# A change to a kernel

A Trainium2 kernel in raw Bass. Each change is traced through the code before it is run; then its result is given, and at the end why.

## The inputs

From the reference program:

~~~python
kernel_name = 'mk_conv_attn_hybrid_d2_conv_nhwc768_r4_fec9df'
~~~

The reference program's inputs, by name, type and shape:

~~~text
x: float32 [4, 16, 16, 192]
L0_conv_gate_w: float32 [8, 192]
L0_conv_fc1_w: float32 [8, 512, 192]
L0_conv_fc1_b: float32 [8, 512]
L0_conv_fc2_w: float32 [8, 192, 512]
L0_conv_fc2_b: float32 [8, 192]
L0_conv_w1_w: float32 [512, 192]
L0_conv_w1_b: float32 [512]
L0_conv_w3_w: float32 [512, 192]
L0_conv_w3_b: float32 [512]
L0_conv_w2_w: float32 [192, 512]
L0_conv_w2_b: float32 [192]
L1_attn_w_qkv: float32 [576, 192]
L1_attn_w_out: float32 [192, 192]
L1_attn_b_out: float32 [192]
L1_ffn_w_gate: float32 [192, 16]
L1_ffn_expert_bias: float32 [16]
L1_ffn_wg: float32 [16, 192, 384]
L1_ffn_wu: float32 [16, 192, 384]
L1_ffn_wd: float32 [16, 384, 192]
L1_ffn_swg: float32 [192, 384]
L1_ffn_swu: float32 [192, 384]
L1_ffn_swd: float32 [384, 192]
~~~

## The kernel

This version passes the check below. Parts that the changes do not touch are left out, as marked.

~~~python
from contextlib import ExitStack
import numpy as np
import concourse.bass as bass
from concourse import mybir
ALU = mybir.AluOpType
ACT = mybir.ActivationFunctionType
AXX = mybir.AxisListType.X
F32 = mybir.dt.float32
F32R = mybir.dt.float32r
I32 = mybir.dt.int32
U32 = mybir.dt.uint32
P = 128
IMAGES, TOKENS_IMG = 4, 256
T = IMAGES * TOKENS_IMG
NT = T // P
C = 192
CH = 96
NCH = C // CH
# ... lines 19 to 22 left out
HC = HEADS // HPC
QKC = 2 * HC
HALF = T // 2
TOPK = 2
E0, I0 = 8, 512
E1, I1 = 16, 384
NB0 = TOPK * T // P + E0 - 1
NB1 = TOPK * T // P + E1 - 1
EMPTY_ROW = 8192
C_IDENT = 0
# ... lines 33 to 42 left out
def constants():
# ... lines 44 to 53 left out
    c[:, C_BLK:C_BLK + NB1 + 1] = P * np.arange(NB1 + 1)[None, :]
    e = np.arange(E1)
    c[:E1, C_SUBT:C_SUBT + NT * E1] = np.tile(e[:, None] < e[None, :], (1, NT))
    c[:, C_SUM:C_SUM + HPC] = n[:, None] == n[None, 0:HPC] * HG + D
    c[:, C_LOW] = -1.0 * (n % HG >= D)
    return c
# ... lines 60 to 66 stand in the diff
        self.gap_exp = sem(f"L{n}_gap_exp")
        self.before_ready = sem(f"L{n}_before_ready")
# ... lines 69 to 73 left out
        self.expert_ready = sem(f"L{n}_expert_ready")
        self.in_blk_ready = sem(f"L{n}_in_blk_ready")
# ... lines 76 to 90 stand in the diff
        self.up_ps = sem(f"L{n}_up_ps")
        self.gate_act = sem(f"L{n}_gate_act")
        self.hid_ready = sem(f"L{n}_hid_ready")
        self.hid_t_ps = sem(f"L{n}_hid_t_ps")
        self.hid_t_ready = sem(f"L{n}_hid_t_ready")
        self.y_ps = sem(f"L{n}_y_ps")
# ... lines 97 to 103 stand in the diff
            return ctx.enter_context(nc.sbuf_tensor(name, shape, dt))
        def sem(name):
            return ctx.enter_context(nc.semaphore(name))
        bank = ctx.enter_context(nc.psum_tensor("bank", [P, 8, 512], F32))
        xn_rows = [nc.dram_tensor(f"xn_rows{l}", [T, C], F32).ap() for l in range(2)]
        y_rows = [nc.dram_tensor(f"y_rows{l}", [TOPK * T, C], F32).ap() for l in range(2)]
        def by_tile(ap):
            return ap.rearrange("(j p) c -> p j c", p=P)
        const = sb("const", [P, C_ALL])
        ident = const[:, C_IDENT:C_IDENT + P]
# ... lines 114 to 121 left out
        ones = sb("ones", [P, P])
        with nc.sbuf_tensor("w_first", [P, E1 * NCH * 2 * I1], F32) as w_first:
# ... lines 124 to 160 left out
        def w_parts(k, c, m):
            o = NCH * QKC * P + k * C if c is None else (k * QKC + c) * P
            return w_high[:, o:o + m], w_low[:, o:o + m]
        w_second = sb("w_second", [P, E1 * (I1 // P) * C])
        fc2 = w_second[:, 0:E0 * (I0 // P) * C]
# ... lines 166 to 172 stand in the diff
            with nc.sbuf_tensor("xn_low", [P, NCH, T], F32R) as xn_low:
                pass
        at_place = sb("at_place", [P, TOPK * NT, P], F32R)
        in_blk = sb("in_blk", [P, TOPK * NT, NB1 + 1], F32R)
        eq_blk = sb("eq_blk", [P, TOPK * NT, NB1 + 1])
        TABLES = TOPK * NT * (P + 2 * (NB1 + 1))
        sb("behind_tables", [P, 4096 - TABLES])
        def scratch_at(o, *dims):
            n = int(np.prod(dims))
            ap = scratch[:, o:o + n]
            return ap.rearrange("p (a b) -> p a b", a=dims[0]) if len(dims) == 2 else ap.rearrange(
                "p (a b c) -> p a b c", a=dims[0], b=dims[1])
        x_tok = sb("x_tok", [P, NT, C])
# ... lines 186 to 197 left out
        tok_stats = sb("tok_stats", [P, NT, 6])
        tok_mv = sb("tok_mv", [P, NT, 2])
# ... lines 200 to 206 stand in the diff
        top8 = sb("top8", [P, NT, 8])
        top8i = sb("top8i", [P, NT, 8], U32)
        choice = sb("choice", [P, NT, TOPK])
        gap = sb("gap", [P, NT])
        gap_e = sb("gap_e", [P, NT])
# ... lines 212 to 219 stand in the diff
        count_i = sb("count_i", [E1, 1], I32)
        count_i2 = sb("count_i2", [E1, 1], I32)
# ... lines 222 to 228 stand in the diff
        slot_j = sb("slot_j", [P, 2, TOPK * NT], I32)
        slot_f = sb("slot_f", [P, 2, TOPK * NT])
        empty = sb("empty", [P, NB1 + 1])
        slot_row = sb("slot_row", [P, NB1 + 1], I32)
        slot_tok = sb("slot_tok", [P, NB1 + 1], I32)
        rows = [sb(f"rows{i}", [P, C]) for i in range(2)]
# ... lines 235 to 237 left out
        hid_t = sb("hid_t", [P, I0])
# ... lines 239 to 241 left out
        def y_back_at(ap, tiles):
# ... lines 243 to 250 stand in the diff
        o_inv = sb("o_inv", [P, 2, HPC])
        o_inv_wide = act_h[:, 0:2 * P].rearrange("p (a g d) -> p a g d", a=2, g=HPC)
        q_high = [act_h, hid_t]
        e1 = [scratch_at(1024 * i, 4, TOKENS_IMG) for i in range(3)]
        p2_t = [scratch_at(3072, 4, TOKENS_IMG),
                xn_t_room[:, 0, :].rearrange("p (a b) -> p a b", a=4),
                g_room[:].rearrange("p a (b c) -> p (a b) c", b=2)]
        s_const, s_gate0, s_sh0, s_fc1, s_fc2 = (sem(n) for n in (
# ... lines 259 to 262 left out
        s_qkvw, w_high_ready, w_low_ready, xn_low_ready = (
# ... lines 264 to 270 stand in the diff
        var_ready, std_ready = sem("var_ready"), sem("std_ready")
# ... lines 272 to 277 left out
        for l, (E, NB, I) in enumerate(((E0, NB0, I0), (E1, NB1, I1))):
            layers.append(Layer(l, E, NB, I, (hid0, hid1)[l], sem))
        L0, L1 = layers
# ... lines 281 to 290 left out
        def chained(eng, s):
            n = [0]
            def step(ins):
                n[0] += 1
                ins.then_inc(s, 1)
            def join():
                eng.wait_ge(s, n[0])
            def go(ins):
                step(ins)
                join()
# ... lines 301 to 310 left out
        SUMS_AT = TOKENS_IMG
# ... lines 312 to 331 stand in the diff
                sp.dma_start(x_t[:, k], d["x_t"][:, k]).then_inc(s_x[k], 16)
            sp.dma_start(const[:, 0:C_TRI], d["const"][:, 0:C_TRI]).then_inc(s_const, 16)
            sp.dma_start(gate_w[0][:], d["gate0"]).then_inc(s_gate0, 16)
            sp.dma_start(w13, d["w13"]).then_inc(s_w13, 16)
# ... lines 336 to 347 stand in the diff
            sp.dma_start(wqkv[:, NCH * QKC * P:], d["wv"].rearrange("p k c -> p (k c)")).then_inc(s_qkvw, 16)
            sp.dma_start(gate_w[1][0:CH], d["gate1"]).then_inc(s_gate1, 16)
# ... lines 350 to 370 stand in the diff
                sp.dma_start(wg_up[:, e], d["gate_up"][:, e]).then_inc(s_w1a, 16)
            sp.wait_ge(xn_tok_ready, 2 * NT)
# ... lines 373 to 382 stand in the diff
            pool.wait_ge(L.slots_ready, 1)
            pool.wait_ge(xn_stored, 16 * (L.l + 1))
            def gather(b):
                pool.indirect_dma_start(
                    rows[b % 2][:], None, xn_rows[L.l],
                    bass.IndirectOffsetOnAxis(slot_tok[:, b:b + 1].bitcast(U32), 0),
                    bounds_check=T - 1, oob_is_err=False).then_inc(L.rows_in[b % 2], 16)
            def scatter(b):
                pool.wait_ge(L.y_ready, b + 1)
                pool.indirect_dma_start(
                    y_rows[L.l], bass.IndirectOffsetOnAxis(slot_row[:, b:b + 1].bitcast(U32), 0), y[b % 2][:], None,
                    bounds_check=TOPK * T - 1, oob_is_err=False).then_inc(L.scattered[b % 2], 16)
# ... lines 395 to 399 left out
            for b in range(L.NB):
                scatter(b)
                if b + AHEAD <= L.NB:
                    pool.wait_ge(L.rows_t_ps, b + AHEAD - 1)
# ... lines 404 to 410 stand in the diff
            for n, (ap, v) in enumerate(fills):
# ... lines 412 to 417 stand in the diff
                if c:
                    pool.wait_ge(spread_ps, c)
                nc.gpsimd.tensor_copy(o_inv_wide.rearrange("p a g d -> p (a g) d"),
                                      bc(o_inv[:].rearrange("p a g -> p (a g)"), 2, [P, 2 * HPC, HG])
                                      ).then_inc(wide_ready, 1)
            pool_blocks(pool, L1)
        def tp_bank(which, n):
            return 6 + n % 2 if which == 0 else (1, 2, 6, 7)[n] if which == 1 else (1, 2, 0, 7)[n]
        def act_norm_transposes(act, which, pairs):
            for n in pairs:
                act.wait_ge(tp_ps, which * (NT // 2) + n + 1)
                src = bank[:, tp_bank(which, n), :]
                if which == 0:
                    ins = nc.scalar.copy(xn_tok[:, 2 * n:2 * n + 2, :],
                                         src[:, 0:2 * C].rearrange("p (j c) -> p j c", c=C))
                else:
                    ins = nc.scalar.copy((xn_high if which == 1 else xn_t)[0:CH, :, 2 * n * P:(2 * n + 2) * P],
                                         src[0:CH].rearrange("p (k t) -> p k t", k=NCH))
                ins.then_inc(tp_out, 1)
        def act_std(act, which, half):
            act.wait_ge(var_ready, 2 * which + half)
            tiles = tok_rstd[:, half * NT // 2:(half + 1) * NT // 2]
            nc.scalar.sqrt(tiles, tiles).then_inc(std_ready, 1)
        def act_shared(act, L, s):
            ic = s % L.IC
            act.wait_ge(L.sh_a_ps, s + 1)
            if s >= 2:
                act.wait_ge(L.sh_h_ready, s - 1)
# ... lines 446 to 451 left out
        def act_rows(act, L, b):
            act.wait_ge(L.rows_t_ps, b + 1)
            nc.scalar.copy(rows_t[0:CH], bank[0:CH, 0, 0:NCH * P].rearrange("p (k t) -> p k t", k=NCH)
                           ).then_inc(L.rows_t_ready, 1)
        def act_block(act, L, b):
# ... lines 457 to 459 left out
            else:
                if not isinstance(b, int) or b > 0:
# ... lines 462 to 468 stand in the diff
                act.wait_ge(s_qkvw, 32)
                nc.scalar.copy(w_high, wqkv).then_inc(w_high_ready, 1)
            with act.Fori(0, (L.NB - 1) // 2) as i:
# ... lines 472 to 476 left out
        def _(act):
            act.wait_ge(var_ready, 1)
            nc.scalar.sqrt(grp_rstd[:], grp_rstd[:]).then_inc(std_ready, 1)
            for s in range(2 * L0.IC):
                act_shared(act, L0, s)
                if s == 0:
                    act_norm_transposes(act, 0, range(NT // 2))
# ... lines 484 to 490 stand in the diff
            for n in range(2 * QKC):
                c, half = n % QKC, n // QKC
                if n == SECOND_HALF:
                    act_norm_transposes(act, 1, (2, 3))
# ... lines 495 to 534 left out
            act_norm_transposes(act, 2, (0, 1))
            act_std(act, 2, 1)
            act_shared(act, L1, 0)
            act_norm_transposes(act, 2, (2, 3))
            for s in range(1, 2 * L1.IC):
                act_shared(act, L1, s)
# ... lines 541 to 546 stand in the diff
            step, join, go = chained(dve, dve_c)
            for k in range(NCH):
                dve.wait_ge(s_x[k], 16)
                for img in range(IMAGES):
                    step(v.bn_stats(chan_stats[:, k * IMAGES + img, :],
# ... lines 552 to 559 left out
            v.tensor_tensor(chan_dev[:], chan_dev[:], chan_mv[:, :, 1], ALU.add).then_inc(dev_ready, 1)
# ... lines 561 to 565 left out
            for img in range(IMAGES):
                for k in range(NCH):
                    n = k * IMAGES + img
                    span = slice(img * TOKENS_IMG, (img + 1) * TOKENS_IMG)
                    v.tensor_scalar(xn_t[0:CH, k, span], x_t[:, k, span], grp_mean[:, n:n + 1],
                                    grp_rstd[:, n:n + 1], ALU.subtract, ALU.mult).then_inc(xn_t_ready, 1)
            def route(L, stage):
                E, NBP = L.E, L.NB + 1
                if stage == "top2":
# ... lines 575 to 593 left out
                    for n, back in enumerate((1, 2, 4)):
                        dst = scan[:, n + 1, SCAN_PAD:, 0:E] if n < 2 else before[:, 1:, 0:E]
                        ins = v.tensor_tensor(dst, scan[:, n, SCAN_PAD:, 0:E],
                                              scan[:, n, SCAN_PAD - back:SCAN_PAD - back + NT, 0:E], ALU.add)
                        if n < 2:
                            go(ins)
                    ins.then_inc(L.before_ready, 1)
                elif stage == "weights":
                    dve.wait_ge(L.gap_exp, 1)
# ... lines 603 to 614 stand in the diff
                    go(v.tensor_scalar(count_i2[0:E], count_i[0:E], 7, 7, ALU.arith_shift_right,
                                       ALU.arith_shift_left))
                    go(v.tensor_copy(padded[0:E], count_i2[0:E]))
                    v.tensor_scalar(padded_b[0:E], ones[0:E, :], padded[0:E, 0:1], None, ALU.mult
                                    ).then_inc(L.pads_ready, 1)
                elif stage == "ended":
# ... lines 621 to 633 left out
                elif stage == "expert":
                    dve.wait_ge(L.expert_ps, 1)
                    for g, size in enumerate(L.sizes):
                        v.tensor_scalar(blk_weights[:, g, 0:NBP], bank[0:1, 3, 264:264 + NBP], float(E - 1),
                                        float(size), ALU.min, ALU.mult).then_inc(L.expert_ready, 1)
# ... lines 639 to 644 left out
                elif stage == "places":
                    n = TOPK * NT
                    v.tensor_tensor(at_place[:], bc(iota, 1, [P, n, P]), bc(slot_f[:, 0, :], 2, [P, n, P]),
                                    ALU.is_equal).then_inc(L.at_place_ready, 1)
                elif stage == "slots":
                    dve.wait_ge(L.slots_ps, 1)
                    row = bank[:, 6, 0:NBP]
                    go(v.tensor_scalar(empty[:, 0:NBP], row, 0.0, float(EMPTY_ROW + 1), ALU.is_equal, ALU.mult))
# ... lines 653 to 663 stand in the diff
                dve.wait_ge(L.sh_g_ready, s + 1)
                if L.l and half:
                    dve.wait_ge(xn_stored, 32)
                    dve.wait_ge(tp_ps, NT // 2 * 3)
                dst = L.hid[half][ic]
                if L.l == 0:
                    ins = v.scalar_tensor_tensor(dst, bank[:, 1 + s % 2, :], b13[:, 1, ic:ic + 1],
                                                 g_sh[s % 2][:], ALU.add, ALU.mult)
# ... lines 672 to 697 stand in the diff
                    q = slice(q * qkv_size // 4, (q + 1) * qkv_size // 4)
# ... lines 699 to 703 left out
            def product(L, b):
                dve.wait_ge(L.up_ps, b + 1)
                dve.wait_ge(L.gate_act, b + 1)
                v.tensor_tensor(act_h[:, 0:I1], bank[:, 6, 0:I1], act_g[:], ALU.mult).then_inc(L.hid_ready, 1)
            def result(L, b, u, turn):
# ... lines 709 to 727 stand in the diff
                        b = i * 2 + (u + 3)
                        hid_copy(L, b - 1)
                        if L.l:
                            product(L, b)
                        result(L, b - 1, u, i + 1)
                hid_copy(L, L.NB - 1)
                result(L, L.NB - 1, (L.NB - 1) % 2, (L.NB - 1) // 2)
            def ln_stats(half):
                tiles = range(half * NT // 2, (half + 1) * NT // 2)
                for j in tiles:
                    step(v.bn_stats(tok_stats[:, j, :], x_tok[:, j, :]))
                join()
                for j in tiles:
                    step(v.bn_aggr(tok_mv[:, j, :], tok_stats[:, j, :]))
                join()
                t = slice(tiles[0], tiles[-1] + 1)
                v.tensor_scalar(tok_rstd[:, t], tok_mv[:, t, 1], 1e-5, None, ALU.add).then_inc(var_ready, 1)
            def ln_rows(which, half):
                tiles = range(half * NT // 2, (half + 1) * NT // 2)
                t = slice(tiles[0], tiles[-1] + 1)
                dve.wait_ge(std_ready, 2 * which + half)
                go(v.reciprocal(tok_rstd[:, t], tok_rstd[:, t]))
                for j in tiles:
                    v.tensor_scalar(xn_tok[:, j, :], x_tok[:, j, :], tok_mv[:, j, 0:1], tok_rstd[:, j:j + 1],
                                    ALU.subtract, ALU.mult).then_inc(xn_tok_ready, 1)
            def stage(L, s):
                if isinstance(s, int):
                    shared(L, s)
                else:
                    route(L, s)
# ... lines 758 to 777 stand in the diff
                    xn_low_parts((2, 3))
                span = slice(half * HALF, (half + 1) * HALF)
                dve.wait_ge(high_ready, n + 1)
                if c < HC:
                    ins = v.scalar_tensor_tensor(q_parts[:, c, span], q_high[n % 2][:], minus_low,
                                                 bank[:, n % 6, :], ALU.mult, ALU.add)
# ... lines 784 to 841 left out
            ln_rows(2, 0)
            out_norm(N_CHUNKS - 1)
            residual(IMAGES - 1)
            ln_stats(1)
# ... lines 846 to 858 stand in the diff
                return slice(j * P, (j + 1) * P)
            def route(L, stage):
                E, NBP = L.E, L.NB + 1
                if stage == "count":
                    pe.wait_ge(L.before_ready, 1)
                    pe.matmul(bank[0:E, 3, 256:257], before[:, NT, 0:E], ones[:, 0:1],
                              start=True, stop=True).then_inc(L.count_ps, 1)
                elif stage == "rank":
                    pe.wait_ge(L.pads_ready, 1)
                    pe.wait_ge(s_tables, 16)
                    pe.wait_ge(tp_out, NT // 2)
                    dst = bank[:, 7, 0:NT * E].rearrange("p (j e) -> p j e", e=E)
                    subt = const[0:E, C_SUBT:C_SUBT + NT * E1].rearrange("p (j e) -> p j e", e=E1)[:, :, 0:E]
                    pe.matmul(dst, tri, scan[:, 0, SCAN_PAD:, 0:E], start=True, stop=False)
                    pe.matmul(dst, ones[:], before[:, 0:NT, 0:E], start=False, stop=False)
                    pe.matmul(dst, padded_b[0:E, :], subt, start=False, stop=True)
                    pe.matmul(bank[0:E, 3, 260:261], subt[:, 0, :], padded[0:E, :], start=True, stop=False)
                    pe.matmul(bank[0:E, 3, 260:261], ident[0:E, 0:E], padded[0:E, :], start=False, stop=True
                              ).then_inc(L.rank_ps, 1)
                elif stage == "expert":
                    pe.wait_ge(L.ended_ready, 1)
                    pe.matmul(bank[0:1, 3, 264:264 + NBP], ones[0:E, 0:1], ended[0:E, 0:NBP],
                              start=True, stop=True).then_inc(L.expert_ps, 1)
                elif stage == "slots":
                    n = TOPK * NT
                    pe.wait_ge(L.in_blk_ready, 1)
                    pe.wait_ge(L.at_place_ready, 1)
                    dst = bank[:, 6, 0:NBP]
                    for m in range(n):
# ... lines 888 to 900 stand in the diff
                    kr = rows_k if k == 1 else CH
# ... lines 902 to 905 left out
            def shared(L, s, g):
                half, ic = s // L.IC, s % L.IC
                w = w13 if L.l == 0 else sh1
                bk, done = ((4, L.sh_a_ps), (1, L.sh_c_ps))[g]
                if s >= 2:
                    pe.wait_ge(L.sh_g_ready if g == 0 else L.sh_h_ready, s - 1)
                for k in range(NCH):
                    ins = pe.matmul(bank[:, bk + s % 2, :], w[:, k, g, ic * P:(ic + 1) * P],
                                    xn_t[0:CH, k, half * HALF:(half + 1) * HALF],
                                    start=(k == 0), stop=(k == NCH - 1))
                ins.then_inc(done, 1)
            def out_tile(L, j):
                w = w2 if L.l == 0 else sh1d[:]
                half = j // (NT // 2)
# ... lines 920 to 938 stand in the diff
                    ins = pe.transpose(bank[0:CH, 0, tile(k)], rows[u][:, k * CH:(k + 1) * CH], ident)
                ins.then_inc(L.rows_t_ps, 1)
            def weights(L, b, g):
                tensor, size = (w_first, w_second)[g], L.sizes[g]
                start = pe.value_load(blk_weights[0:1, g, bass.ds(b, 1)], min_val=0, max_val=(L.E - 1) * size)
                def part(rows, o, n):
                    return tensor[0:rows, o:o + (L.E - 1) * size + n][:, bass.ds(start, n)]
                return part
            def first(L, b, w):
                pe.wait_ge(L.rows_t_ready, b + 1)
                if L.l == 0:
                    for k in range(NCH):
                        kr = CH + k
                        ins = pe.matmul(bank[:, 5, :], rows_t[0:kr, k, :], w(kr, k * I0, I0),
                                        start=(k == 0), stop=(k == NCH - 1))
                    ins.then_inc(L.first_ps, 1)
                else:
                    for g, done in enumerate((L.first_ps, L.up_ps)):
                        for k in range(NCH):
                            ins = pe.matmul(bank[:, 5 + g, 0:I1], rows_t[0:CH, k, :], w(CH, (k * 2 + g) * I1, I1),
                                            start=(k == 0), stop=(k == NCH - 1))
                        ins.then_inc(done, 1)
# ... lines 961 to 965 left out
            def second(L, b, w, first_block=False):
                pe.wait_ge(L.hid_t_ready, b + 1)
                if not first_block:
                    pe.wait_ge(L.y_ready, b)
                for ic in range(L.IC):
                    ins = pe.matmul(bank[:, 1, 0:C], hid_t[:, tile(ic)],
                                    w(P, ic * C, C),
# ... lines 973 to 982 stand in the diff
                    pe.wait_ge(s_fc1, 32)
                    pe.wait_ge(s_fc2, 16)
# ... lines 985 to 991 stand in the diff
                rows_transpose(L, 2, 0, 1)
                second(L, 0, weights(L, 0, 1), True)
                hid_transpose(L, 1)
                first(L, 2, weights(L, 2, 0))
                rows_transpose(L, 3, 1, 1)
                second(L, 1, weights(L, 1, 1))
                with pe.Fori(0, (L.NB - 3) // 2) as i:
                    w1 = weights(L, i * 2 + 3, 0)
                    for u in range(2):
                        b = i * 2 + (u + 3)
                        hid_transpose(L, b - 1)
                        first(L, b, w1)
                        w2 = weights(L, b - 1, 1)
                        rows_transpose(L, b + 1, u, i + 2)
                        if u == 0:
                            w1 = weights(L, b + 1, 0)
                        second(L, b - 1, w2)
                hid_transpose(L, L.NB - 1)
                second(L, L.NB - 1, weights(L, L.NB - 1, 1))
# ... lines 1011 to 1018 left out
            def stage(L, s):
                if isinstance(s, tuple):
                    if L.l == 0 and s == (0, 0):
                        pe.wait_ge(s_w13, 32)
# ... lines 1023 to 1028 stand in the diff
                        if j % 2 == 0:
                            pe.wait_ge(xn_t_ready, NCH * (j // 2 + 1))
                        logits(L, j)
                elif s == "rows":
                    for n in range(NT // 2):
                        if n >= 2:
                            pe.wait_ge(tp_out, n - 1)
                        for m in range(2):
                            for k in range(NCH):
                                ins = pe.transpose(bank[:, tp_bank(0, n), (m * NCH + k) * CH:(m * NCH + k + 1) * CH],
                                                   xn_t[0:CH, k, tile(2 * n + m)], ident[0:CH, 0:CH])
                        ins.then_inc(tp_ps, 1)
                else:
                    route(L, s)
# ... lines 1043 to 1050 stand in the diff
                    for k in range(NCH):
                        for m in range(2):
# ... lines 1053 to 1065 stand in the diff
                for k in range(NCH):
                    w, x = w_parts(k, c, P), [a[0:CH, k, half * HALF:(half + 1) * HALF] for a in (xn_high, xn_low)]
# ... lines 1068 to 1085 left out
            pe.wait_ge(parts_ready, 2 * QKC)
# ... lines 1087 to 1173 left out
            for j in range(NT // 2):
                logits(L1, j)
            pe.wait_ge(x_new, IMAGES)
            norm_transposes(2, 1)
            shared(L1, 1, 0)
            pe.wait_ge(tp_out, NT // 2 * 3)
            for j in range(NT // 2, NT):
# ... lines 1181 to 1191 stand in the diff
    from concourse.bass_utils import run_bass_kernel_spmd
    a = {k: np.asarray(v) for k, v in inputs.items()}
    def chunks(w):
        return w.reshape(NCH, CH, -1).transpose(1, 0, 2)
    x = a["x"].reshape(T, C)
    qkv = a["L1_attn_w_qkv"].reshape(3, HEADS, D, C)
# ... lines 1198 to 1201 left out
    arrays = {
        "x": x,
        "x_t": chunks(x.T),
        "const": constants(),
        "gate0": chunks(a["L0_conv_gate_w"].T),
# ... lines 1207 to 1214 stand in the diff
        .reshape(P, -1),
        "wqk": chunks(qk.reshape(-1, C).T).reshape(CH, NCH, QKC, P),
        "wv": chunks(a["L1_attn_w_qkv"][2 * C:].T),
        "wo": wo.reshape(HC, P, C).transpose(1, 0, 2),
        "gate1": chunks(a["L1_ffn_w_gate"]),
        "bias1": a["L1_ffn_expert_bias"].reshape(1, E1),
# ... lines 1221 to 1234 left out
~~~

## The check

Each version is built for the chip and then run in the instruction-level simulator with its race detector on. The run must end, and the outputs must be finite and agree with the reference within bounds. A version can fail by a data race, a semaphore race, a deadlock, NaN or inf, wrong values, a read of memory that it has not written, or a refusal by the build. The simulator fills memory that was never written with NaN and refuses most reads of bytes that still belong to an earlier tile.

## Change 1, to the kernel above

~~~diff
--- before.py
+++ after.py
@@ -60,7 +60,7 @@
 class Layer:
     def __init__(self, n, experts, blocks, inner, hid, sem):
         self.l, self.E, self.NB, self.I, self.IC, self.hid = n, experts, blocks, inner, inner // P, hid
-        self.sizes = (NCH * (n + 1) * inner, self.IC * C)
+        self.sizes = (NCH * (n + 1) * inner, self.IC * C) + (() if n else (C,))
         self.rows_in = [sem(f"L{n}_rows_in{i}") for i in range(2)]
         self.logits_ps = sem(f"L{n}_logits_ps")
         self.gap_ready = sem(f"L{n}_gap_ready")
@@ -76,15 +76,10 @@
         self.at_place_ready = sem(f"L{n}_at_place_ready")
         self.slots_ps = sem(f"L{n}_slots_ps")
         self.slots_ready = sem(f"L{n}_slots_ready")
-        self.comb_ready = sem(f"L{n}_comb_ready")
-        self.comb_ps = sem(f"L{n}_comb_ps")
-        self.comb_out = sem(f"L{n}_comb_out")
         self.sh_a_ps = sem(f"L{n}_sh_a_ps")
         self.sh_c_ps = sem(f"L{n}_sh_c_ps")
         self.sh_g_ready = sem(f"L{n}_sh_g_ready")
         self.sh_h_ready = sem(f"L{n}_sh_h_ready")
-        self.sh_y_ps = sem(f"L{n}_sh_y_ps")
-        self.sh_y_ready = sem(f"L{n}_sh_y_ready")
         self.rows_t_ps = sem(f"L{n}_rows_t_ps")
         self.rows_t_ready = sem(f"L{n}_rows_t_ready")
         self.first_ps = sem(f"L{n}_first_ps")
@@ -97,7 +92,9 @@
         self.y_ready = sem(f"L{n}_y_ready")
         self.scattered = [sem(f"L{n}_scattered{i}") for i in range(2)]
         self.y_in = [sem(f"L{n}_y_in{i}") for i in range(4)]
-        self.merged = sem(f"L{n}_merged")
+        self.diag_ready = sem(f"L{n}_diag_ready")
+        self.sum_ps = sem(f"L{n}_sum_ps")
+        self.sum_ready = sem(f"L{n}_sum_ready")
 def build(nc, d, out):
     with ExitStack() as ctx:
         def sb(name, shape, dt=F32):
@@ -166,7 +163,8 @@
         per_expert = NCH * 2 * I1
         EARLY = a // per_expert
         MIDDLE = (a + 3 * HC * T) // per_expert
-        comb_t = w_second[0:E0 + 1, E0 * (I0 // P) * C:E0 * (I0 // P) * C + T]
+        fc2_b = w_second[:, E0 * (I0 // P) * C:(E0 * (I0 // P) + E0) * C]
+        w2_b = w_second[:, (E0 * (I0 // P) + E0) * C:(E0 * (I0 // P) + E0 + 1) * C]
         with nc.sbuf_tensor("scratch", [P, 4096], F32) as scratch:
             pass
         with nc.sbuf_tensor("xn_high", [P, NCH, T], F32R) as xn_high:
@@ -200,7 +198,6 @@
         tok_rstd = sb("tok_rstd", [P, NT])
         gate_w = [sb("gate0", [CH, NCH, E0]), sb("gate1", [CH + 1, NCH, E1])]
         b13 = sb("b13", [P, 2, I0 // P])
-        b2 = sb("b2", [E0 + 1, C])
         sh1 = sb("sh1", [CH, NCH, 2, I1])
         sh1d = sb("sh1d", [P, I1 // P, C])
         logit = sb("logit", [P, NT, E1])
@@ -212,8 +209,6 @@
         gap_1 = sb("gap_1", [P, NT])
         weight = sb("weight", [P, TOPK, NT])
         picked = sb("picked", [P, TOPK, NT, E1])
-        comb = sb("comb", [P, NT, E0 + 1])
-        comb_a = sb("comb_a", [P, NT, E0])
         SCAN_PAD = NT // 2
         scan = sb("scan", [P, 3, SCAN_PAD + NT, E1])
         before = sb("before", [P, NT + 1, E1])
@@ -222,7 +217,7 @@
         padded = sb("padded", [E1, 1])
         padded_b = sb("padded_b", [E1, P])
         ended = sb("ended", [E1, NB1 + 1])
-        blk_weights = sb("blk_weights", [1, 2, NB1 + 1], I32)
+        blk_weights = sb("blk_weights", [1, 3, NB1 + 1], I32)
         at_rank = sb("at_rank", [P, TOPK, NT, E1])
         slot = sb("slot", [P, TOPK, NT])
         slot_i = sb("slot_i", [P, TOPK * NT], I32)
@@ -243,8 +238,9 @@
             return ap.rearrange("p (k j c) -> p k j c", k=TOPK, j=tiles)
         y_back = [[y_back_at(w_first[:, o:o + TOPK * NT // 2 * C], NT // 2)
                    for o in (E0 * NCH * I0, E0 * NCH * I0 + NCH * 2 * I0 + (I0 // P) * (C + T))],
-                  [y_back_at(scratch[:, o:o + TOPK * NT // 4 * C], NT // 4)
+                  [y_back_at(w_first[:, o:o + TOPK * NT // 4 * C], NT // 4)
                    for o in range(0, TOPK * NT * C, TOPK * NT // 4 * C)]]
+        diag_w = scratch_at(0, TOPK * NT, P)
         neg_max = sb("neg_max", [P, 4, 4])
         exp_sum = sb("exp_sum", [P, 4, 4])
         exp_inv = sb("exp_inv", [P, 2, 4])
@@ -264,7 +260,7 @@
             sem("qkv_w_loaded"), sem("qkv_w_high_ready"), sem("qkv_w_low_ready"), sem("xn_low_ready"))
         s_w13, s_tables = sem("w13_loaded"), sem("tables_loaded")
         filled = sem("fills_done")
-        x_tok_in = sem("x_tok_loaded")
+        x_tok_in, s_fc2b, x_biased = sem("x_tok_loaded"), sem("fc2_bias_loaded"), sem("x_biased")
         act_c, dve_c, pool_c = sem("act_own"), sem("dve_own"), sem("pool_own")
         chan_ready, dev_ready = sem("chan_stats_ready"), sem("chan_dev_ready")
         gmean_ps, gvar_ps = sem("group_mean_in_psum"), sem("group_var_in_psum")
@@ -312,20 +308,27 @@
         PASSES = ((0, 0), (1, 0), (0, 1))
         plan = {
             0: (["logits", (0, 0), (0, 1), "rows", (1, 0), "count", (1, 1), "rank", (2, 0), "expert", (2, 1), (3, 0),
-                 (3, 1), "slots", (4, 0), (4, 1), (5, 0), (5, 1), "comb", (6, 0), (6, 1), (7, 0), (7, 1)],
-                ["top2", 0, "pads", 1, "ended", "expert", "blocks", "places", 2, "slots", 3, "weights", 4, "comb", 5, 6,
-                 7]),
+                 (3, 1), "slots", (4, 0), (4, 1), (5, 0), (5, 1), (6, 0), (6, 1), "first rows", (7, 0), (7, 1)],
+                ["top2", 0, "pads", 1, "ended", "expert", "blocks", "places", 2, "slots", 3, "weights", 4, "diag0", 5,
+                 "diag1", 6, 7]),
             1: ([(1, 1), (2, 0), "count", (2, 1), "rank", (3, 0), "expert", (3, 1), (4, 0), (4, 1), (5, 0), "slots",
-                 (5, 1)],
+                 (5, 1), "out0", "out1", "out2", "first rows"],
                 [0, "top2", 1, "pads", 2, "ended", "expert", "blocks", "places", 3, "slots", 4, 5, "weights"]),
         }
-        OUT_AHEAD = (0, 4)
-        def out_bank(j):
-            return 3 + j % 2
+        SUM_BANKS = ((0, 3, 4, 5, 6, 7, 3, 4), (2, 3, 4, 0, 5, 6, 7, 1))
+        def sum_at(L, j):
+            return bank[:, SUM_BANKS[L.l][j], 0:C]
         SECOND_HALF = 3
         def bc(ap, axis, shape):
             return ap.unsqueeze(axis).to_broadcast(shape)
         block = ctx.enter_context(nc.Block())
+        def bring_back(eng, L, k):
+            for i in range(2):
+                eng.wait_ge(L.scattered[i], 16 * ((L.NB + 1 - i) // 2))
+            parts = len(y_back[L.l])
+            for q in range(parts):
+                eng.dma_start(y_back[L.l][q][:, k], by_tile(y_rows[L.l])
+                              [:, k * NT + q * NT // parts:k * NT + (q + 1) * NT // parts]).then_inc(L.y_in[q], 16)
         @block.sync
         def _(sp):
             for k in range(NCH):
@@ -336,12 +339,12 @@
             sp.dma_start(b13[:], d["b13"]).then_inc(s_w13, 16)
             sp.dma_start(const[:, C_TRI:], d["const"][:, C_TRI:]).then_inc(s_tables, 16)
             sp.dma_start(w2, d["w2"]).then_inc(s_sh0, 16)
-            sp.dma_start(b2[0:E0, :], d["fc2_b"]).then_inc(s_sh0, 16)
-            sp.dma_start(b2[E0:E0 + 1, :], d["w2_b"]).then_inc(s_sh0, 16)
             sp.dma_start(x_tok[:], by_tile(d["x"])).then_inc(x_tok_in, 16)
+            sp.dma_start(w2_b, d["w2_b"]).then_inc(x_tok_in, 16)
             sp.dma_start(fc1[0:CH], d["fc1"]).then_inc(s_fc1, 16)
             sp.dma_start(fc1[CH:CH + 1, :, 1, :], d["fc1_b"]).then_inc(s_fc1, 16)
             sp.dma_start(fc2, d["fc2"]).then_inc(s_fc2, 16)
+            sp.dma_start(fc2_b, d["fc2_b"]).then_inc(s_fc2b, 16)
             sp.wait_ge(tp_out, NT // 2)
             sp.dma_start(by_tile(xn_rows[0]), xn_tok[:]).then_inc(xn_stored, 16)
             sp.dma_start(wqkv[:, 0:NCH * QKC * P], d["wqk"].rearrange("p k c m -> p (k c m)")).then_inc(s_qkvw, 16)
@@ -350,21 +353,12 @@
             sp.dma_start(gate_w[1][CH:CH + 1, 1, :], d["bias1"]).then_inc(s_gate1, 16)
             sp.dma_start(sh1[:], d["sh1"]).then_inc(s_sh1, 16)
             sp.dma_start(sh1d[:], d["sh1d"]).then_inc(s_sh1, 16)
-            def bring_back(L):
-                for i in range(2):
-                    sp.wait_ge(L.scattered[i], 16 * ((L.NB + 1 - i) // 2))
-                parts = len(y_back[L.l])
-                for q in range(parts):
-                    for k in range(TOPK):
-                        sp.dma_start(y_back[L.l][q][:, k], by_tile(y_rows[L.l])
-                                     [:, k * NT + q * NT // parts:k * NT + (q + 1) * NT // parts]
-                                     ).then_inc(L.y_in[q], 16)
-            bring_back(L0)
+            bring_back(sp, L0, 0)
             sp.wait_ge(L0.y_ps, NB0)
             sp.dma_start(wo, d["wo"]).then_inc(s_attw, 16)
             for e in range(EARLY):
                 sp.dma_start(wg_up[:, e], d["gate_up"][:, e]).then_inc(s_w1a, 16)
-            sp.wait_ge(L0.sh_y_ps, NT)
+            sp.wait_ge(x_biased, 1)
             sp.dma_start(w_second[:], d["down"]).then_inc(s_w1b, 16)
             sp.wait_ge(sc_ps, N_PAIRS)
             for e in range(EARLY, MIDDLE):
@@ -373,10 +367,10 @@
             sp.dma_start(by_tile(xn_rows[1]), xn_tok[:]).then_inc(xn_stored, 16)
             for e in range(MIDDLE, E1):
                 sp.dma_start(wg_up[:, e], d["gate_up"][:, e]).then_inc(s_w1a, 16)
-            bring_back(L1)
+            bring_back(sp, L1, 0)
             for q in range(4):
                 t = slice(q * NT // 4, (q + 1) * NT // 4)
-                sp.wait_ge(L1.merged, q + 1)
+                sp.wait_ge(L1.sum_ready, (q + 1) * NT // 4)
                 sp.dma_start(by_tile(out)[:, t], x_tok[:, t]).then_inc(out_done, 16)
             sp.wait_ge(out_done, 16 * 4)
         def pool_blocks(pool, L):
@@ -404,7 +398,7 @@
                     gather(b + AHEAD)
         @block.gpsimd
         def _(pool):
-            fills = [(ones[:], 1.0), (rows[0][:], 0.0), (rows[1][:], 0.0), (comb[:, :, E0:E0 + 1], 1.0),
+            fills = [(ones[:], 1.0), (rows[0][:], 0.0), (rows[1][:], 0.0),
                      (xn_t[CH:CH + 1, 1, :], 1.0), (rows_t[CH:CH + 1, 1, :], 1.0),
                      (v_tok[:, :, :, D:HG], 0.0), (v_tok[:, :, :, D:D + 1], 1.0),
                      (before[:, 0, :], 0.0), (scan[:], 0.0)]
@@ -412,6 +406,8 @@
                 nc.gpsimd.memset(ap, v).then_inc(pool_c, 1)
                 pool.wait_ge(pool_c, n + 1)
             pool.sem_inc(filled, 1)
+            pool.wait_ge(x_tok_in, 32)
+            nc.gpsimd.tensor_tensor(x_tok[:], x_tok[:], bc(w2_b, 1, [P, NT, C]), ALU.add).then_inc(x_biased, 1)
             pool_blocks(pool, L0)
             for c in range(N_CHUNKS):
                 pool.wait_ge(inv_ready, c + 1)
@@ -462,7 +458,8 @@
                     act.wait_ge(L.hid_ready, b)
                 nc.scalar.activation(act_g[:], bank[:, 5, 0:I1], ACT.Silu).then_inc(L.gate_act, 1)
         def act_blocks(act, L):
-            act_rows(act, L, 0)
+            if L.l:
+                act_rows(act, L, 0)
             act_block(act, L, 0)
             act_rows(act, L, 1)
             if L.l == 0:
@@ -484,7 +481,10 @@
                 if s == 3:
                     act.wait_ge(L0.gap_ready, 1)
                     nc.scalar.activation(gap_e[:], gap[:], ACT.Exp).then_inc(L0.gap_exp, 1)
+                if s == 6:
+                    act_rows(act, L0, 0)
             act_blocks(act, L0)
+            bring_back(act, L0, 1)
             act_std(act, 1, 0)
             act_std(act, 1, 1)
             act_norm_transposes(act, 1, (0, 1))
@@ -541,6 +541,7 @@
             act.wait_ge(L1.gap_ready, 1)
             nc.scalar.activation(gap_e[:], gap[:], ACT.Exp).then_inc(L1.gap_exp, 1)
             act_blocks(act, L1)
+            bring_back(act, L1, 1)
         @block.vector
         def _(dve):
             v = nc.vector
@@ -603,12 +604,12 @@
                     go(v.tensor_scalar(gap_1[:], gap_e[:], 1.0, None, ALU.add))
                     go(v.reciprocal(weight[:, 0, :], gap_1[:]))
                     go(v.tensor_tensor(weight[:, 1, :], gap_e[:], weight[:, 0, :], ALU.mult))
-                    if L.l == 0:
-                        w = [bc(weight[:, k, :], 2, [P, NT, E]) for k in range(TOPK)]
-                        go(v.tensor_tensor(comb_a[:], picked[:, 0, :, 0:E], w[0], ALU.mult))
-                        go(v.tensor_tensor(comb[:, :, 0:E], picked[:, 1, :, 0:E], w[1], ALU.mult))
-                        v.tensor_tensor(comb[:, :, 0:E], comb[:, :, 0:E], comb_a[:], ALU.add
-                                        ).then_inc(L.comb_ready, 1)
+                elif stage in ("diag0", "diag1"):
+                    k = int(stage[-1])
+                    dve.wait_ge(L.slots_ps, 1)
+                    for j in range(NT):
+                        v.tensor_scalar(diag_w[:, k * NT + j, :], ident, weight[:, k, j:j + 1], None, ALU.mult
+                                        ).then_inc(L.diag_ready, 1)
                 elif stage == "pads":
                     dve.wait_ge(L.count_ps, 1)
                     go(v.tensor_scalar(count_i[0:E], bank[0:E, 3, 256:257], float(P - 1), None, ALU.add))
@@ -653,11 +654,6 @@
                     go(v.scalar_tensor_tensor(slot_row[:, 0:NBP], row, -1.0, empty[:, 0:NBP], ALU.add, ALU.add))
                     v.tensor_scalar(slot_tok[:, 0:NBP], slot_row[:, 0:NBP], EMPTY_ROW | (T - 1), None,
                                     ALU.bitwise_and).then_inc(L.slots_ready, 1)
-                elif stage == "comb":
-                    for half in range(2):
-                        dve.wait_ge(L.comb_ps, half + 1)
-                        v.tensor_copy(comb_t[:, half * HALF:(half + 1) * HALF], bank[0:E0 + 1, 7 * half, :]
-                                      ).then_inc(L.comb_out, 1)
             def shared(L, s):
                 half, ic = s // L.IC, s % L.IC
                 dve.wait_ge(L.sh_c_ps, s + 1)
@@ -672,26 +668,11 @@
                 else:
                     ins = v.tensor_tensor(dst, bank[:, 1 + s % 2, :], g_sh[s % 2][:], ALU.mult)
                 ins.then_inc(L.sh_h_ready, 1)
-            def out_tile(L, j):
+            def add_tile(L, j):
+                dve.wait_ge(L.sum_ps, j + 1)
                 if L.l == 0 and j == 0:
-                    dve.wait_ge(x_tok_in, 16)
-                dve.wait_ge(L.sh_y_ps, j + 1)
-                v.tensor_tensor(x_tok[:, j, :], bank[:, out_bank(j), 0:C], x_tok[:, j, :], ALU.add
-                                ).then_inc(L.sh_y_ready, 1)
-            def merge(L, q):
-                dve.wait_ge(L.sh_y_ready, NT)
-                dve.wait_ge(L.y_in[q], 16 * TOPK)
-                tiles = NT // len(y_back[L.l])
-                for k in range(TOPK):
-                    for m in range(tiles):
-                        j = q * tiles + m
-                        ins = v.scalar_tensor_tensor(x_tok[:, j, :], y_back[L.l][q][:, k, m, :],
-                                                     weight[:, k, j:j + 1], x_tok[:, j, :], ALU.mult, ALU.add)
-                        if k < TOPK - 1 or m < tiles - 1:
-                            step(ins)
-                    if k < TOPK - 1:
-                        join()
-                ins.then_inc(L.merged, 1)
+                    dve.wait_ge(x_biased, 1)
+                v.tensor_tensor(x_tok[:, j, :], x_tok[:, j, :], sum_at(L, j), ALU.add).then_inc(L.sum_ready, 1)
             def w_low_parts():
                 dve.wait_ge(w_high_ready, 1)
                 for q in range(4):
@@ -709,19 +690,31 @@
                 dve.wait_ge(L.y_ps, b + 1)
                 if not isinstance(turn, int) or turn > 0:
                     dve.wait_ge(L.scattered[u], turn * 16)
-                v.tensor_copy(y[u][:], bank[:, 1, 0:C]).then_inc(L.y_ready, 1)
+                if L.l:
+                    ins = v.tensor_copy(y[u][:], bank[:, 1, 0:C])
+                else:
+                    at = dve.value_load(blk_weights[0:1, 2, bass.ds(b, 1)], min_val=0, max_val=(E0 - 1) * C)
+                    ins = v.tensor_tensor(y[u][:], bank[:, 1, 0:C], fc2_b[:, bass.ds(at, C)], ALU.add)
+                ins.then_inc(L.y_ready, 1)
             def blocks(L):
                 if L.l:
                     product(L, 0)
+                else:
+                    dve.wait_ge(s_fc2b, 16)
+                    dve.wait_ge(L.expert_ready, len(L.sizes))
                 hid_copy(L, 0)
                 if L.l:
                     product(L, 1)
                 result(L, 0, 0, 0)
+                if L.l:
+                    route(L, "diag0")
                 hid_copy(L, 1)
                 if L.l:
                     product(L, 2)
                 result(L, 1, 1, 0)
-                if L.l == 0:
+                if L.l:
+                    route(L, "diag1")
+                else:
                     w_low_parts()
                 with dve.Fori(0, (L.NB - 3) // 2) as i:
                     for u in range(2):
@@ -758,20 +751,24 @@
             for s in plan[0][1]:
                 stage(L0, s)
             blocks(L0)
-            for j in range(NT):
-                out_tile(L0, j)
-            for half in range(2):
-                merge(L0, half)
-                dve.wait_ge(L0.merged, half + 1)
-                ln_stats(half)
-                ln_rows(1, half)
+            for j in range(NT // 2):
+                add_tile(L0, j)
+            dve.wait_ge(L0.sum_ready, NT // 2)
+            ln_stats(0)
+            ln_rows(1, 0)
             def xn_low_parts(pairs):
                 for n in pairs:
                     dve.wait_ge(tp_out, NT // 2 + n + 1)
                     t = slice(2 * n * P, (2 * n + 2) * P)
                     v.tensor_tensor(xn_low[0:CH, :, t], bank[0:CH, tp_bank(1, n), :].rearrange("p (k t) -> p k t", k=NCH),
                                     xn_high[0:CH, :, t].bitcast(F32), ALU.subtract).then_inc(xn_low_ready, 1)
-            xn_low_parts((0, 1))
+            for j in range(NT // 2, NT):
+                add_tile(L0, j)
+                if j == NT - 2:
+                    xn_low_parts((0, 1))
+            dve.wait_ge(L0.sum_ready, NT)
+            ln_stats(1)
+            ln_rows(1, 1)
             for n in range(2 * QKC):
                 c, half = n % QKC, n // QKC
                 if n == SECOND_HALF:
@@ -846,13 +843,9 @@
             ln_rows(2, 1)
             for s in plan[1][1]:
                 stage(L1, s)
-            for j in range(OUT_AHEAD[1]):
-                out_tile(L1, j)
             blocks(L1)
-            for j in range(OUT_AHEAD[1], NT):
-                out_tile(L1, j)
-            for q in range(4):
-                merge(L1, q)
+            for j in range(NT):
+                add_tile(L1, j)
         @block.tensor
         def _(pe):
             def tile(j):
@@ -888,13 +881,6 @@
                         ins = pe.matmul(dst, at_place[:, m, :], in_blk[:, m, 0:NBP],
                                         start=(m == 0), stop=(m == n - 1))
                     ins.then_inc(L.slots_ps, 1)
-                elif stage == "comb":
-                    pe.wait_ge(L.comb_ready, 1)
-                    for half in range(2):
-                        for j in range(NT // 2):
-                            ins = pe.transpose(bank[0:E0 + 1, 7 * half, tile(j)],
-                                               comb[:, half * NT // 2 + j, :], ident)
-                        ins.then_inc(L.comb_ps, 1)
             def logits(L, j):
                 rows_k = CH + 1 if L.l else CH
                 for k in range(NCH):
@@ -920,19 +906,25 @@
                 pe.wait_ge(L.sh_h_ready, (half + 1) * L.IC)
                 if j == 0:
                     pe.wait_ge(L.sh_g_ready, 2 * L.IC)
-                    pe.wait_ge(L.expert_ready, 2)
+                    pe.wait_ge(L.sh_h_ready, 2 * L.IC)
+                    pe.wait_ge(L.expert_ready, len(L.sizes))
                     if L.l == 0:
-                        pe.wait_ge(L.comb_out, 2)
-                        pe.wait_ge(s_sh0, 48)
-                if j >= 2:
-                    pe.wait_ge(L.sh_y_ready, j - 1)
-                dst = bank[:, out_bank(j), 0:C]
-                if L.l == 0:
-                    pe.matmul(dst, comb_t[:, tile(j)], b2[:], start=True, stop=False)
+                        pe.wait_ge(s_sh0, 16)
+                if SUM_BANKS[L.l][j] == 0:
+                    pe.wait_ge(L.rows_t_ready, L.NB + 1)
+                if SUM_BANKS[L.l][j] == 1:
+                    pe.wait_ge(L.y_ready, L.NB)
                 for ic in range(L.IC):
-                    ins = pe.matmul(dst, L.hid[half][ic][:, tile(j % (NT // 2))], w[:, ic, :],
-                                    start=(L.l == 1 and ic == 0), stop=(ic == L.IC - 1))
-                ins.then_inc(L.sh_y_ps, 1)
+                    pe.matmul(sum_at(L, j), L.hid[half][ic][:, tile(j % (NT // 2))], w[:, ic, :],
+                              start=(ic == 0), stop=False)
+            def add_experts(L, j):
+                pe.wait_ge(L.diag_ready, TOPK * NT)
+                tiles = NT // len(y_back[L.l])
+                pe.wait_ge(L.y_in[j // tiles], 16 * TOPK)
+                for k in range(TOPK):
+                    ins = pe.matmul(sum_at(L, j), diag_w[:, k * NT + j, :], y_back[L.l][j // tiles][:, k, j % tiles, :],
+                                    start=False, stop=(k == TOPK - 1))
+                ins.then_inc(L.sum_ps, 1)
             def rows_transpose(L, b, u, n):
                 pe.wait_ge(L.rows_in[u], (n + 1) * 16)
                 for k in range(NCH):
@@ -973,10 +965,8 @@
                                     start=(ic == 0), stop=(ic == L.IC - 1))
                 ins.then_inc(L.y_ps, 1)
             def blocks(L):
-                pe.wait_ge(L.expert_ready, 2)
-                if L.l == 0:
-                    pe.wait_ge(L.comb_out, 2)
-                rows_transpose(L, 0, 0, 0)
+                pe.wait_ge(L.expert_ready, len(L.sizes))
+                w0 = weights(L, 0, 0)
                 pe.wait_ge(L.sh_g_ready, 2 * L.IC)
                 pe.wait_ge(L.sh_h_ready, 2 * L.IC)
                 if L.l == 0:
@@ -985,7 +975,7 @@
                 else:
                     pe.wait_ge(s_w1a, 16 * E1)
                     pe.wait_ge(s_w1b, 16)
-                first(L, 0, weights(L, 0, 0))
+                first(L, 0, w0)
                 rows_transpose(L, 1, 1, 0)
                 hid_transpose(L, 0)
                 first(L, 1, weights(L, 1, 0))
@@ -1023,6 +1013,10 @@
                     if L.l == 0 and s[0] in (0, L.IC):
                         pe.wait_ge(xn_t_ready, NCH * IMAGES // 2 * (s[0] // L.IC + 1))
                     shared(L, *s)
+                elif s == "first rows":
+                    rows_transpose(L, 0, 0, 0)
+                elif s in ("out0", "out1", "out2"):
+                    out_tile(L, int(s[-1]))
                 elif s == "logits":
                     pe.wait_ge(s_gate0, 16)
                     for j in range(NT):
@@ -1043,8 +1037,6 @@
             for s in plan[0][0]:
                 stage(L0, s)
             blocks(L0)
-            for j in range(NT):
-                out_tile(L0, j)
             def norm_transposes(which, half):
                 for n in (2 * half, 2 * half + 1):
                     pe.wait_ge(xn_tok_ready, (which - 1) * NT + 2 * (n + 1))
@@ -1053,13 +1045,25 @@
                             ins = pe.transpose(bank[0:CH, tp_bank(which, n), (k * 2 + m) * P:(k * 2 + m + 1) * P],
                                                xn_tok[:, 2 * n + m, k * CH:(k + 1) * CH], ident)
                     ins.then_inc(tp_ps, 1)
+            for j in range(6):
+                out_tile(L0, j)
+            for j in range(6):
+                add_experts(L0, j)
+            pe.wait_ge(L0.sum_ready, 2)
+            out_tile(L0, 6)
+            add_experts(L0, 6)
             norm_transposes(1, 0)
+            pe.wait_ge(L0.sum_ready, 3)
+            out_tile(L0, 7)
+            add_experts(L0, 7)
             pe.wait_ge(xn_low_ready, 2)
             pe.wait_ge(w_low_ready, 4)
             for n in range(2 * QKC):
                 c, half = n % QKC, n // QKC
                 if n == SECOND_HALF:
                     norm_transposes(1, 1)
+                    pe.wait_ge(L0.sum_ready, NT)
+                if n == QKC:
                     pe.wait_ge(xn_low_ready, 4)
                 if n >= 6:
                     pe.wait_ge(parts_ready, n - 5)
@@ -1181,11 +1185,11 @@
                 logits(L1, j)
             for s in plan[1][0]:
                 stage(L1, s)
-            for j in range(OUT_AHEAD[1]):
+            blocks(L1)
+            for j in range(3, NT):
                 out_tile(L1, j)
-            blocks(L1)
-            for j in range(OUT_AHEAD[1], NT):
-                out_tile(L1, j)
+            for j in range(NT):
+                add_experts(L1, j)
 _OUT = ((4, 16, 16, C), "float32")
 def kernel(**inputs):
     import concourse.bacc as bacc
@@ -1207,8 +1211,8 @@
         "w13": np.stack([chunks(a["L0_conv_w1_w"].T), chunks(a["L0_conv_w3_w"].T)], 2),
         "b13": np.stack([a["L0_conv_w1_b"].reshape(-1, P).T, a["L0_conv_w3_b"].reshape(-1, P).T], 1),
         "w2": a["L0_conv_w2_w"].T.reshape(I0 // P, P, C).transpose(1, 0, 2),
-        "fc2_b": a["L0_conv_fc2_b"],
-        "w2_b": a["L0_conv_w2_b"].reshape(1, C),
+        "fc2_b": np.broadcast_to(a["L0_conv_fc2_b"].reshape(1, -1), (P, E0 * C)),
+        "w2_b": np.broadcast_to(a["L0_conv_w2_b"].reshape(1, C), (P, C)),
         "fc1": a["L0_conv_fc1_w"].transpose(2, 0, 1).reshape(NCH, CH, E0, I0).transpose(1, 2, 0, 3),
         "fc1_b": a["L0_conv_fc1_b"].reshape(1, E0, I0),
         "fc2": a["L0_conv_fc2_w"].transpose(2, 0, 1).reshape(I0 // P, P, E0, C).transpose(1, 2, 0, 3)
~~~

### Trace

1. The diff, hunk by hunk.
- `sizes` gains `(C,)` for layer 0. The comb, `sh_y` and `merged` semaphores go; `diag_ready`, `sum_ps`, `sum_ready` come.
- `comb_t` goes; `fc2_b` and `w2_b` become slices of `w_second`. `b2`, `comb`, `comb_a` go. `blk_weights` becomes [1, 3, NB1+1].
- `y_back[1]` moves from `scratch` to `w_first`; `diag_w` takes `scratch` 0..2047. `s_fc2b` and `x_biased` are new.
- Plans, `SUM_BANKS` and `bring_back` (k=0 on SP, k=1 on ACT) change.
- SP: new loads, and `down` waits on `x_biased`.
- Pool: adds `w2_b` to `x_tok`.
- ACT: row copy 0 moves to s == 6, plus `bring_back(act, ...)`.
- DVE: `diag0/1`, `add_tile`, bias in `result`, and a new order of layer norm 1 and `xn_low_parts`.
- PE: `out_tile`, `add_experts`, "first rows", and a new order around `norm_transposes(1, ...)`.
- Host: bias arrays broadcast over 128 rows.

2. Space in `w_second`. Its width is 16·3·192 = 9216. `fc2` takes 0..6143, `fc2_b` 6144..7679, `w2_b` 7680..7871, so all fit. `down` overwrites all three. SP has by then waited for every scatter (so every `result` read of `fc2_b` is done), `L0.y_ps` ≥ NB0 (PE is done with `fc2`) and `x_biased` (Pool is done with `w2_b`). Closed.

3. Bias add on Pool. `x_tok_in` gets 16 + 16 from exactly two DMAs and the wait is for 32, the full count, so both landed. The operands are SBUF, legal for GpSimd. DVE's first `add_tile` waits on `x_biased`. Closed.

4. Expert bias. The "expert" stage writes g = 2 with `min(E-1) * 192`, at most 1344, and 1344 + 192 = 1536 is the width of `fc2_b`. DVE waits `expert_ready` ≥ 3 and `s_fc2b` ≥ 16 before the first `value_load`. `y = h·W + b`, later scaled by `weight`, equals the removed comb term. Closed.

5. `diag_w` against the tables. `at_place` is 16·128 = 2048 words at the start of `scratch`, exactly the bytes of `diag_w`. Are they overwritten too early? `dve.wait_ge(L.slots_ps, 1)` follows the last matmul reading `at_place`. `weight` is joined by `go`. `ident` was already used by PE before `slots_ps`. Closed.

6. `diag_w` against `xn_high`, which is allocated where `scratch` was released. Norm transpose pairs 0 and 1 make ACT write words 0..511 and 1024..1535, which are the diagonals of tiles 0..3 for k = 0 and 1. PE still owes `add_experts(L0, 7)`, which reads 896..1023 and 1920..2047, so there is no overlap. Tiles 0..3 were consumed before `tp_ps` rises, as the Trainium skill's TensorE page says matmuls complete in program order. Pair 3 covers tile 7, but comes after `add_experts(L0, 7)`. Closed.

7. PSUM banks, layer 0. Tiles 0..5 use 0, 3, 4, 5, 6, 7. Tile 6 reuses bank 3 (tile 1) after `sum_ready` ≥ 2; tile 7 reuses bank 4 (tile 2) after ≥ 3. Bank 0 waits `rows_t_ready` ≥ 24: ACT copies rows 0 and 1, then 11 trips of two, giving 24. The q/k products from n = 3 on run after `sum_ready` ≥ 8; n = 0 uses bank 0, read by then; n = 1 and 2 use banks 1 and 2 after `xn_low_ready` ≥ 2. Closed.

8. `y_back`. Each `y_in[q]` receives 16 from SP and 16 from ACT, and PE waits for 32, the total. In layer 1 the bytes are `w_first` 0..3071, the weights of experts 0 and 1. Both queues wait for all scatters, hence after the last `first`. Closed.

9. "first rows". PE waits `rows_in[0]` ≥ 16, which needs `slots_ready` from DVE's "slots" stage, earlier than anything depending on this transpose. ACT's `act_rows` after s == 6 needs only `rows_t_ps` ≥ 1. PE's (7, 0) needs `sh_g_ready` ≥ 6. No cycle here.

10. Order around layer norm 1, with values. `var_ready`: ACT's opening wait is 1 for the group variance; `ln_stats(0)` makes 2 and `ln_stats(1)` makes 3. This agrees with `act.wait_ge(var_ready, 2 * which + half)`: 2 and 3 for which = 1, then 4 and 5 for which = 2. `tp_out`: 4 after the rows stage, and its fifth increment is the first copy of `act_norm_transposes(act, 1, (0, 1))`.
DVE now runs tiles 0..3, `ln_stats(0)` (`var_ready` = 2), `ln_rows(1, 0)` with `std_ready` ≥ 2, tiles 4, 5, 6, then at `if j == NT - 2:` `xn_low_parts((0, 1))`. Its first line, `dve.wait_ge(tp_out, NT // 2 + n + 1)`, asks for 5. Only afterwards come tile 7 and `ln_stats(1)`, the source of `var_ready` = 3.

11. Can ACT give `tp_out` = 5? Its unchanged lines read `act_std(act, 1, 0)`, `act_std(act, 1, 1)`, `act_norm_transposes(act, 1, (0, 1))`. `act_std(act, 1, 0)` passes at 2. `act_std(act, 1, 1)` waits for `var_ready` ≥ 3. So ACT waits for `ln_stats(1)`, which sits behind DVE's wait for `tp_out` ≥ 5, and that sits behind ACT's own wait.
Could another increment break the cycle? `tp_out` is raised in `act_norm_transposes`, and ACT issues its instructions in order. An extra early `var_ready` would shift the thresholds 2, 4 and 5 too, letting ACT take square roots before their variances; the passing kernel's numbering excludes it. In the earlier version DVE ran both `ln_stats` before `xn_low_parts`, so that ACT order was harmless.

12. PE does not help. It finishes `norm_transposes(1, 0)` with `xn_tok_ready` = 4, issues tile 7, then stops at `pe.wait_ge(xn_low_ready, 2)`. SP waits for later attention progress and Pool for `inv_ready`. Nothing raises either semaphore.

13. Layer 1 in brief. `out0..out2` use banks 2, 3, 4 after `sh_h_ready` and `sh_g_ready` reach 2·IC and `expert_ready` ≥ 2. The bank of `hid_transpose` lies in left-out lines. This part comes after the stop and does not decide.

14. Weighing. Buffer reuse, counts and banks before layer norm 1 close. The ACT–DVE cycle of steps 10 and 11 does not depend on the schedule and is met in layer 0's tail: DVE at `tp_out` ≥ 5, ACT at `var_ready` ≥ 3. The forecast is a deadlock.

Verdict before the run: it deadlocks (chance of passing: 3 in 100).

### Result

The version deadlocked.

~~~text
DeadlockException: Deadlock detected!
simulate(): machine quiescent with 23 timeline(s) still parked — deadlock:
  core 0 I-1372: parked on SemWait { wait: SyncWait { sync_type: semaphore, id: 133, ant_name: Some("norm_transposes_copied"), wait_mode: sem_ge_imm, wait_value: Some(5), wait_reg: None }, receive_overhead_ns: 7 }
  core 0 I-2562: parked on SemWait { wait: SyncWait { sync_type: semaphore, id: 115, ant_name: Some("xn_low_ready"), wait_mode: sem_ge_imm, wait_value: Some(2), wait_reg: None }, receive_overhead_ns: 12 }
  core 0 I-328: parked on SemWait { wait: SyncWait { sync_type: semaphore, id: 228, ant_name: Some("inverse_sums_ready"), wait_mode: sem_ge_imm, wait_value: Some(1), wait_reg: None }, receive_overhead_ns: 35 }
[cut]
~~~

## Trying a fix

Steps 10 and 11 found it. I-1372, parked on `norm_transposes_copied` at 5, matches DVE's `tp_out` wait; I-2562, `xn_low_ready` at 2, is PE behind it. The rest is cut. ACT must copy pairs 0 and 1 before `act_std(act, 1, 1)`; reordering ACT keeps DVE's early `xn_low_parts((0, 1))`.

~~~diff
--- before.py
+++ after.py
@@ -487,6 +487,6 @@
             bring_back(act, L0, 1)
             act_std(act, 1, 0)
+            act_norm_transposes(act, 1, (0, 1))
             act_std(act, 1, 1)
-            act_norm_transposes(act, 1, (0, 1))
             for n in range(2 * QKC):
                 c, half = n % QKC, n // QKC
~~~

After `std_ready` = 2, DVE's rows let PE raise `tp_ps` to 5 and 6, ACT raises `tp_out` to 5 and 6, and DVE reaches `ln_stats(1)`, which releases `act_std(act, 1, 1)`. All counts stay the same. The copies still avoid tile 7's diagonals. The risk is a hidden second fault, chiefly layer 1's bank 2 held across its blocks, where the bank of `hid_transpose` is not printed. Chance of passing: 80 in 100.

The patched version passed the check.

The pass confirms that the order of ACT's two calls was the fault and that no second fault lay behind it in the simulator; the patched version was not run on a chip. The patch cures the cycle and adds no wait. It gives up only the early place of `act_std(act, 1, 1)`, now behind two copies. The cycle could also be broken on DVE, by moving `xn_low_parts((0, 1))` after `ln_stats(1)`, at the cost of the change's early placement.

## Why change 1 failed

The deciding rule is that a wait blocks every later instruction of its engine's stream; the code shows which waits stand in front of which increments. Before the change DVE ran `ln_stats` for both halves ahead of `xn_low_parts((0, 1))`, so ACT could take both square roots before its copies without closing a cycle. A chip would hang too (not run), since these are real semaphore waits.

The trace in hindsight. The forecast was right, and steps 10 and 11 decided it. Recounts agree: 2·8 + 7 = 23 blocks and 24 row copies, 7·192 = 1344, and 0..3071 for the layer 1 `y_back`. Step 13 left the bank of `hid_transpose` open because its lines are left out; the deadlock did not settle it, but the patched version keeps those lines and passes the simulator.

To carry over. When a change moves a consumer's wait ahead of that engine's later producing work, walk the partner engine's unchanged program order and check that the awaited increment does not sit, directly or through other engines, behind a wait for that same later work.
